# A change to a kernel

A Trainium2 kernel in raw Bass for eight cores. Each change is traced through the code before it is run; then its result is given, and at the end why.

## The inputs

From the reference program:

~~~python
kernel_name = 'mk_conv_preact_d2_conv_nchw128_67c502'
_drawn_inputs = setup_inputs
def setup_inputs(seed: int = 0):
    np.random.seed(seed)
    _w = jnp.asarray
    def _rec_inputs():
        import jax
        import jax.numpy as jnp
        _gk = jax.random.key(seed)
        x = -0.000125 + 0.9999 * jax.random.normal(jax.random.fold_in(_gk, 1), (16, 128, 128, 128), jnp.float32)
        return x
    x = _rec_inputs()
    def _L0_conv_setup():
        import jax, jax.numpy as jnp
        import numpy as np
        key = jax.random.key(seed)
        k1, k2 = jax.random.split(key)
        x = jax.random.normal(k1, (16, 128, 128, 128), dtype=jnp.float32)
        weight = jax.random.normal(k2, (128, 128, 3, 3), dtype=jnp.float32)
        return {'x': x, 'weight': weight}
    _L0_conv_all = _L0_conv_setup()
    _L0_conv_in = {k: v for k, v in _L0_conv_all.items() if k in ('weight', )}
    del _L0_conv_all
    def _L1_conv_setup():
        import jax, jax.numpy as jnp
        import numpy as np
        key = jax.random.key(seed)
        k1, k2 = jax.random.split(key)
        z_e = jax.random.normal(k1, (32, 128, 64, 64), dtype=jnp.float32)
        embedding = jax.random.normal(k2, (512, 128), dtype=jnp.float32)
        return {'z_e': z_e, 'embedding': embedding}
    _L1_conv_all = _L1_conv_setup()
    _L1_conv_in = {k: v for k, v in _L1_conv_all.items() if k in ('embedding', )}
    del _L1_conv_all
    return {
        "x": x,
        "L0_conv_weight": _L0_conv_in["weight"],
        "L1_conv_embedding": _L1_conv_in["embedding"],
    }
def setup_inputs(seed=0):
    import zlib
    import numpy as np
    out = dict(_drawn_inputs(seed))
    spreads = {}
    factors = {}
    for name, (base, spread) in spreads.items():
        noise = np.random.default_rng([zlib.crc32(name.encode()), seed]).standard_normal(out[name].shape)
        drawn = base * np.exp(spread * noise) if base else spread * noise
        out[name] = jnp.asarray(drawn.astype(out[name].dtype))
    for name, factor in factors.items():
        out[name] = (out[name] * factor).astype(out[name].dtype)
    return out
~~~

## The kernel

This version passes the check below.

~~~python
from contextlib import ExitStack
import numpy as np
import concourse.bass as bass
from concourse import mybir
F32 = mybir.dt.float32
F16 = mybir.dt.float16
I32 = mybir.dt.int32
U32 = mybir.dt.uint32
ALU = mybir.AluOpType
ACT = mybir.ActivationFunctionType
AX = mybir.AxisListType
P = 128
CORES = 8
IMGS, H, W = 16 // CORES, 128, 128
CODES = 512
BLOCKS = CODES // P
TAPS = 9
SEGS = 4
KW = 3
PROW = 2
COUPLES = 2 * PROW
ROWS = 4
CH = ROWS * W
TILES = CH // P
CPI = H // ROWS
PPI = CPI // 2
PAIRS = IMGS * PPI
HALO = 2
GROUP = 4
EPS = 1e-5
SLOTS = 2 * TILES
ADDS = (6, 4)
L_VQ = PPI + 2
L_OUT = L_VQ + 1
L_BN = PPI + 1
RING = PAIRS
EARLY = PPI + 2
LOADS = 4
ACT_PAIRS = tuple(range(0, PPI - 2, 2))
BN_PAIRS = [tuple(p for p in range(PPI) if m > 0 or p not in ACT_PAIRS) for m in range(IMGS)]
ACT_SHARE = len(ACT_PAIRS) / PPI
CODE_BUFFERS = 4
PLACES = 4
SCORE_BANKS = 3
SUM_BANKS = 3
FIRST_SUM = 2 * (PAIRS + 1 - L_OUT)
ALL_TILES = PAIRS * SLOTS
ZS = 64.0
WS = 256.0
C_ID, C_GRP = 0, P
C_ALL = 2 * P
SU_EMAX = 3
SU_SCALED = 16
SU_SEGS = SU_SCALED + 3
SU_DONE = SU_SEGS + 2 * KW
CODES_SPLIT = 8 + BLOCKS + TILES
CODES_DONE = CODES_SPLIT + 3 * BLOCKS + 1
GN_DVE = 8
GN_TURN = {(1, 0): 0, (1, 1): 1, (2, 0): 2, (2, 1): 3}
GN_SLOT = {(1, 1): {"means": (PPI - 3, 0), "sums": (PPI - 3, 6), "variance": (PPI - 2, 0), "root": (PPI - 2, 1),
                    "scalars": (PPI - 2, 3)},
           (2, 0): {"sums": (L_VQ - 2, 7), "variance": (L_VQ - 1, 0), "root": (L_VQ - 1, 1),
                    "scalars": (L_VQ - 1, 2)},
           (2, 1): {"sums": (PAIRS, 5), "variance": (PAIRS, 6), "root": (PAIRS, 7), "scalars": (PAIRS + 1, 0)}}
Z_LATE = (L_VQ - 1, 3)
def gn_now(part, t, j):
    for gn, slots in GN_SLOT.items():
        if slots.get(part) == (t, j):
            return gn
    return None
def adds(p, n=0):
    return ADDS[0] * min(p, PPI) + ADDS[1] * max(p - PPI, 0) + n
def constants():
    c = np.zeros((P, C_ALL), np.float32)
    c[:, C_ID:C_ID + P] = np.eye(P)
    c[:, C_GRP:C_GRP + P] = np.kron(np.eye(P // GROUP), np.full((GROUP, GROUP), 1.0 / GROUP))
    return c
def walk(step):
    stages = (("build", -1, PAIRS - 1), ("conv", 0, PAIRS), ("end", 1, PAIRS + 1), ("zb", -1, PAIRS - 2),
              ("vq", L_VQ, PAIRS + L_VQ), ("vq_next", L_VQ - 1, PAIRS + L_VQ - 1),
              ("out", L_OUT, PAIRS + L_OUT), ("out_late", L_OUT + 1, PAIRS + L_OUT + 1))
    for t in range(-1, PAIRS + L_OUT + 1):
        step(t, {stage for stage, lo, hi in stages if lo <= t < hi})
def tile_of(t, j):
    return SLOTS * (t - L_VQ) + j
def in_parts(p, h):
    return not (p + L_VQ > PAIRS or h == 0 or p == 0)
def parts_made(c, step=1):
    return sum(in_parts(n // 2, n % 2) for n in range(c - step, -1, -step))
def program(nc, x, weight, embedding, const, out):
    ctx = ExitStack()
    with ctx:
        def sb(name, shape, dt=F32):
            return ctx.enter_context(nc.sbuf_tensor(name, shape, dt))
        def pb(name, shape, dt=F32):
            return ctx.enter_context(nc.psum_tensor(name, shape, dt))
        def sem(name):
            return ctx.enter_context(nc.semaphore(name))
        ring = sb("ring", [P, RING, COUPLES, 2, W])
        cst = sb("cst", [P, C_ALL])
        id16 = sb("id16", [P, P], F16)
        grp_px = sb("grp_px", [P, P])
        m1 = sb("m1", [P, COUPLES, W])
        wT = sb("wT", [P, 2, SEGS * KW, P], F16)
        eT = sb("eT", [P, 2, CODES], F16)
        eR = sb("eR", [P, 2, BLOCKS, P], F16)
        code_bias = sb("code_bias", [P, CODES])
        zb = [sb(f"zb{k}", [P, 2 * COUPLES + HALO, W + HALO]) for k in range(2)]
        t32 = [sb(f"t32{k}", [P, COUPLES, W + HALO]) for k in range(2)]
        th = sb("th", [P, 2, SEGS, COUPLES, W + HALO], F16)
        junk = sb("junk", [P, 2 * CH], mybir.dt.bfloat16)
        z32v = [sb(f"z32v{h}", [P, CH]) for h in range(2)]
        eT32 = sb("eT32", [P, CODES])
        zv = [sb(f"zv{h}", [P, 2, CH], F16) for h in range(2)]
        scores = [sb(f"scores{q}", [P, CODES]) for q in range(TILES)]
        best = [sb(f"best{q}", [P, 8]) for q in range(TILES)]
        place = [sb(f"place{n}", [P, TILES, 8], U32) for n in range(PLACES)]
        codes = [sb(f"codes{n}", [P, TILES, P]) for n in range(CODE_BUFFERS)]
        bn = [sb(f"bn{m}", [P, 2 * len(BN_PAIRS[m]), 6]) for m in range(IMGS)]
        mix = sb("mix", [P, 8])
        stat = [None, sb("stat1", [P, 2, PPI, 1]), sb("stat2", [P, 2, PAIRS, 1])]
        neg_shift1 = [sb(f"neg_shift1{m}", [P, 1]) for m in range(IMGS)]
        neg_shift2 = [sb(f"neg_shift2{m}", [P, 1]) for m in range(IMGS)]
        gn_ab = [None] + [[sb(f"gn_ab{k}{m}", [P, 3]) for m in range(IMGS)] for k in (1, 2)]
        gt = sb("gt", [P, 16])
        small = sb("small", [P, 16])
        conv_scale = small[:, 0:1]
        code_scale = small[:, 1:2]
        neg_conv_scale = small[:, 3:4]
        conv_unscale = sb("conv_unscale", [P, 1])[:, :]
        def scratch(slot, shape):
            n = int(np.prod(shape))
            names = "abc"[:len(shape)]
            flat = ring[:, slot:slot + 2].rearrange("p s c e w -> p (s c e w)")[:, 0:n]
            return flat.rearrange(f"p ({' '.join(names)}) -> p {' '.join(names)}",
                                  **{k: v for k, v in zip(names[1:], shape[1:])})
        S0 = EARLY
        w_nat = scratch(S0, [P, TAPS])
        w_mid = scratch(S0 + 2, [KW, P])
        w_sum = scratch(S0 + 6, [KW, P])
        w_seg = scratch(S0 + 4, [SEGS * KW, P])
        e_nat = sb("e_nat", [P, BLOCKS, P])[:, :, :]
        e_sc = sb("e_sc", [P, BLOCKS, P])[:, :, :]
        diag = sb("diag", [P, BLOCKS, P])[:, :, :]
        ones = sb("ones", [P, P])[:, :]
        ps_m = [pb(f"ps_m{s}", [P, CH]) for s in range(SEGS)]
        ps_score = [pb(f"ps_score{k}", [P, CODES]) for k in range(SCORE_BANKS)]
        ps_code = pb("ps_code", [P, CH])
        ps_t16 = [ps[:, 0:P // 2].bitcast(F16) for ps in ps_score[1:3]]
        loaded = [sem(f"loaded{n}") for n in range(LOADS)]
        bn_done = sem("bn_done")
        mix_done = sem("mix_done")
        gathered = [sem(f"gathered{n}") for n in range(CODE_BUFFERS)]
        stored = [sem(f"stored{h}") for h in range(2)]
        stat_done = [None, sem("stat1_done"), sem("stat2_done")]
        zb_done = sem("zb_done")
        t32_done = sem("t32_done")
        thi_done = sem("thi_done")
        th_done = [sem(f"th_done{s}") for s in range(SEGS)]
        seg_done = sem("seg_done")
        x1_done = sem("x1_done")
        x_kept = sem("x_kept")
        m1_done = sem("m1_done")
        sum_begun = sem("sum_begun")
        shift_done = sem("shift_done")
        shift2_done = sem("shift2_done")
        shift_pe = sem("shift_pe")
        gn_means = sem("gn_means")
        z32v_done = sem("z32v_done")
        zhv_done = sem("zhv_done")
        zv_done = [sem(f"zv_done{h}") for h in range(2)]
        score_done = sem("score_done")
        best_done = sem("best_done")
        place_done = sem("place_done")
        code_done = sem("code_done")
        out_done = sem("out_done")
        gn_dve = sem("gn_dve")
        gn_pe = sem("gn_pe")
        gn_act = sem("gn_act")
        gn_scaled = sem("gn_scaled")
        gn_ready = [None, sem("gn_ready1"), sem("gn_ready2")]
        in_const, in_w, in_e = sem("in_const"), sem("in_w"), sem("in_e")
        su_dve = sem("su_dve")
        su_pe = sem("su_pe")
        su_pool = sem("su_pool")
        codes_dve = sem("codes_dve")
        codes_pe = sem("codes_pe")
        xp = x.rearrange("b c (k r) w -> c b k (r w)", r=2 * ROWS)
        ov = out.rearrange("b c (k r) w -> c b k (r w)", r=2 * ROWS)
        def pixels(pair):
            return ring[:, pair % RING, :, :, :].rearrange("p c e w -> p (c e w)")
        def slot(pair, h):
            return pixels(pair)[:, h * CH:(h + 1) * CH]
        def rows(pair, e):
            return ring[:, pair % RING, :, e, :]
        def seg_input(p, s):
            i, j, op = ((1, 2, ALU.add), (2, 1, ALU.subtract), (0, 2, ALU.subtract), (3, 1, ALU.subtract))[s]
            d = [zb[p % 2][:, 2 * (n // 2):2 * (n // 2) + 2 * COUPLES, :].rearrange(
                "p (k e) w -> p k e w", e=2)[:, :, n % 2, :] for n in (i, j)]
            return d[0], d[1], op
        def kept_scaled(p):
            return p >= PPI
        def begun_by_pe(y):
            return y == 0
        def couples(ps):
            return ps[:, :].rearrange("p (k w) -> p k w", w=W)
        def sum_bank(y):
            return ps_m[1 + y % SUM_BANKS][:, :] if y >= FIRST_SUM else ps_code[:, :]
        def gn_bank(gn):
            return ps_m[0] if gn == (2, IMGS - 1) else ps_code
        def wait_loaded(eng, p):
            eng.wait_ge(loaded[p % LOADS], 16 * (p // LOADS + 1))
        def wait_gathered(eng, c):
            eng.wait_ge(gathered[c % CODE_BUFFERS], 16 * TILES * (c // CODE_BUFFERS + 1))
        def transform(eng, p, s):
            if s == 0:
                eng.wait_ge(zb_done, 3 * (p + 1))
            if s >= 2:
                eng.wait_ge(th_done[s - 2], p + 1)
            elif p >= 1:
                eng.wait_ge(th_done[s + 2], p)
            a, b, op = seg_input(p, s)
            eng.tensor_tensor(t32[s % 2][:, :, :], a, b, op).then_inc(t32_done, 1)
        def lo(eng, p, s):
            eng.wait_ge(thi_done, SEGS * p + s + 1)
            eng.tensor_tensor(th[:, 1, s, :, :], t32[s % 2][:, :, :], th[:, 0, s, :, :],
                              ALU.subtract).then_inc(th_done[s], 1)
        def lo_vq(eng, p, h):
            eng.wait_ge(zhv_done, parts_made(2 * p + h) + 1)
            eng.tensor_tensor(zv[h][:, 1, :], z32v[h][:, :], zv[h][:, 0, :], ALU.subtract).then_inc(zv_done[h], 1)
        def lo_vq_on_dve(p, h):
            return in_parts(p, h)
        block = ctx.enter_context(nc.Block())
        @block.sync
        def _(sp):
            sp.dma_start(cst[:, :], const).then_inc(in_const, 16)
            sp.dma_start(w_nat.rearrange("p a b -> p (a b)"),
                         weight.rearrange("o c i j -> o (c i j)")).then_inc(in_w, 16)
            sp.dma_start(e_nat, embedding.rearrange("(b k) c -> k b c", k=P)).then_inc(in_e, 16)
            def load(p):
                if p >= LOADS:
                    sp.wait_ge(loaded[p % LOADS], 16 * (p // LOADS))
                sp.dma_start(pixels(p), xp[:, p // PPI, p % PPI, :]).then_inc(loaded[p % LOADS], 16)
            def store(p):
                sp.wait_ge(out_done, 2 * (p + 1))
                if p >= 2:
                    sp.wait_ge(stored[p % 2], 16 * (p // 2))
                sp.dma_start(ov[:, p // PPI, p % PPI, :], pixels(p)).then_inc(stored[p % 2], 16)
            for p in range(EARLY):
                load(p)
            sp.wait_ge(su_dve, SU_DONE)
            for p in range(EARLY, PAIRS):
                load(p)
            for p in range(PAIRS):
                store(p)
            for n in range(2):
                sp.wait_ge(stored[n], 16 * (PAIRS // 2))
        @block.scalar
        def _(act):
            def gn_root(gn):
                act.wait_ge(gn_dve, GN_DVE * GN_TURN[gn] + 3)
                nc.scalar.activation(gt[:, 6:7], gt[:, 5:6], ACT.Sqrt, scale=-1.0).then_inc(gn_act, 1)
            def stats1(p):
                i = ACT_PAIRS.index(p)
                for n in range(2):
                    if i > 0 or n == 1:
                        act.wait_ge(stat_done[1], 2 * i + n)
                    nc.scalar.activation(junk[:, :], pixels(p), (ACT.Identity, ACT.Square)[n],
                                         bias=neg_shift1[0][:, :], accum_out=stat[1][:, n, i, :]
                                         ).then_inc(stat_done[1], 1)
            def stats2(p, n):
                act.wait_ge(x1_done, adds(p + 1))
                if n == 0 and p % PPI == 0:
                    act.wait_ge(shift2_done, p // PPI + 1)
                if p > 0 or n == 1:
                    act.wait_ge(stat_done[2], 2 * p + n)
                else:
                    act.wait_ge(stat_done[1], 2 * len(ACT_PAIRS))
                nc.scalar.activation(junk[:, :], pixels(p), (ACT.Identity, ACT.Square)[n],
                                     bias=neg_shift2[p // PPI][:, :], accum_out=stat[2][:, n, p, :],
                                     scale=conv_scale if kept_scaled(p) else 1.0
                                     ).then_inc(stat_done[2], 1)
            def scalars(k, m):
                return dict(bias=gn_ab[k][m][:, 1:2], scale=gn_ab[k][m][:, 0:1])
            def z_conv(p):
                m, first = p // PPI, p % PPI == 0
                if first:
                    act.wait_ge(gn_ready[1], m + 1)
                if p >= 1:
                    act.wait_ge(zb_done, 3 * p)
                if p >= 2:
                    act.wait_ge(t32_done, SEGS * (p - 1))
                if first:
                    last = ring[:, (p + PPI - 1) % RING, COUPLES - 1, :, :]
                    nc.scalar.activation(zb[p % 2][:, 0:HALO, HALO:], last, ACT.Identity,
                                         **scalars(1, m)).then_inc(zb_done, 1)
                else:
                    nc.scalar.copy(zb[p % 2][:, 0:HALO, :], zb[(p - 1) % 2][:, 2 * COUPLES:, :]).then_inc(zb_done, 1)
                if p > 0:
                    act.wait_ge(zb_done, 3 * p + 1)
                    nc.scalar.activation(zb[p % 2][:, HALO:, HALO:],
                                         pixels(p).rearrange("p (r w) -> p r w", w=W), ACT.Identity,
                                         **scalars(1, m)).then_inc(zb_done, 1)
                act.wait_ge(zb_done, 3 * p + 2)
                r0 = 0 if first else HALO
                nc.scalar.copy(zb[p % 2][:, r0:, 0:HALO], zb[p % 2][:, r0:, W:]).then_inc(zb_done, 1)
            def hi(p, s):
                n = SEGS * p + s
                act.wait_ge(t32_done, n + 1)
                if p >= 1:
                    act.wait_ge(seg_done, n - SEGS + 1)
                nc.scalar.copy(th[:, 0, s, :, :], t32[s % 2][:, :, :]).then_inc(thi_done, 1)
            def z_vq(p, h):
                c, m = 2 * p + h, p // PPI
                act.wait_ge(gn_ready[2], m + 1)
                act.wait_ge(gn_scaled, m + 1)
                if c >= 2 and in_parts(p - 1, h):
                    act.wait_ge(zv_done[h], parts_made(c, 2))
                elif c >= 2:
                    act.wait_ge(score_done, TILES * (c - 1))
                unit = 2 if kept_scaled(p) else 0
                nc.scalar.activation(z32v[h][:, :], slot(p, h), ACT.Identity, bias=gn_ab[2][m][:, 1:2],
                                     scale=gn_ab[2][m][:, unit:unit + 1]).then_inc(z32v_done, 1)
            def hi_vq(p, h):
                c = 2 * p + h
                if c >= 2:
                    act.wait_ge(score_done, TILES * (c - 1))
                act.wait_ge(z32v_done, c + 1)
                nc.scalar.copy(zv[h][:, 0, :], z32v[h][:, :]).then_inc(zhv_done, 1)
            def keep_x(p, e):
                act.wait_ge(x1_done, adds(p - 1, 3 + e if kept_scaled(p - 1) else 5 + e))
                nc.scalar.mul(couples(ps_m[2 + e]), rows(p, e), conv_unscale).then_inc(x_kept, 1)
            def keep_m1(p):
                act.wait_ge(seg_done, SEGS * p + 1)
                if kept_scaled(p - 1):
                    act.wait_ge(x1_done, adds(p - 1, 2))
                nc.scalar.copy(m1[:, :, :], couples(ps_m[0])).then_inc(m1_done, 1)
            def begin_sum(y):
                if y < FIRST_SUM:
                    act.wait_ge(out_done, y)
                elif y < FIRST_SUM + SUM_BANKS:
                    act.wait_ge(x1_done, adds(PAIRS))
                else:
                    act.wait_ge(out_done, y - SUM_BANKS + 1)
                nc.scalar.mul(sum_bank(y), slot(y // 2, y % 2),
                              conv_scale if kept_scaled(y // 2) else 1.0).then_inc(sum_begun, 1)
            def keep_sum(y):
                act.wait_ge(code_done, y + 1)
                nc.scalar.copy(slot(y // 2, y % 2), sum_bank(y)).then_inc(out_done, 1)
            def step(t, on):
                z_late = t == Z_LATE[0]
                if t == -1:
                    z_conv(0)
                for j in range(SLOTS):
                    if j == 1 and "out_late" in on:
                        keep_sum(2 * (t - 1 - L_OUT) + 1)
                    if j == 1 and "conv" in on and kept_scaled(t):
                        keep_x(t, 1)
                    if j == 2 and "conv" in on and kept_scaled(t):
                        keep_m1(t)
                    if j == 7 and "build" in on and kept_scaled(t + 1):
                        keep_x(t + 1, 0)
                    if j in (1, 3) and "end" in on:
                        stats2(t - 1, j // 2)
                    if j in (3, 7) and "out" in on and not begun_by_pe(2 * (t - L_OUT) + j // 4):
                        begin_sum(2 * (t - L_OUT) + j // 4)
                    if j in (2, 3, 5, 7) and "build" in on:
                        hi(t + 1, {2: 0, 3: 1, 5: 2, 7: 3}[j])
                    if j == (7 if t == -1 else 4) and "zb" in on:
                        z_conv(t + 2)
                    if gn_now("root", t, j) is not None:
                        gn_root(gn_now("root", t, j))
                    if "vq_next" in on:
                        for h in range(2):
                            if j == (Z_LATE[1] if z_late else 2 + 4 * h):
                                z_vq(t + 1 - L_VQ, h)
                                if in_parts(t + 1 - L_VQ, h):
                                    hi_vq(t + 1 - L_VQ, h)
                    if j == 5 and "out" in on:
                        keep_sum(2 * (t - L_OUT))
            act.wait_ge(in_const, 16)
            act.wait_ge(shift_pe, 1)
            nc.scalar.mul(neg_shift1[0][:, :], ps_code[:, 0:1], -1.0).then_inc(shift_done, 1)
            act.wait_ge(shift_done, 1)
            for p in ACT_PAIRS:
                wait_loaded(act, p)
                stats1(p)
            gn_root((1, 0))
            walk(step)
        @block.gpsimd
        def _(pool):
            pool.wait_ge(su_dve, SU_EMAX)
            nc.gpsimd.partition_all_reduce(small[:, 9:10], small[:, 8:9], P,
                                           bass.bass_isa.ReduceOp.max).then_inc(su_pool, 1)
            def gather(i):
                c, q = i // TILES, i % TILES
                pool.wait_ge(place_done, i + 1)
                if c >= CODE_BUFFERS and q == 0:
                    pool.wait_ge(code_done, c - CODE_BUFFERS + 1)
                nc.gpsimd.indirect_dma_start(
                    codes[c % CODE_BUFFERS][:, q, :], None, embedding,
                    bass.IndirectOffsetOnAxis(ap=place[c % PLACES][:, q, 0:1], axis=0)
                    ).then_inc(gathered[c % CODE_BUFFERS], 16)
            def step(t, on):
                z_late = t == Z_LATE[0]
                for j in range(SLOTS):
                    if 0 <= tile_of(t, j) - 2 < ALL_TILES:
                        gather(tile_of(t, j) - 2)
                    if j == 0 and "conv" in on and t < L_VQ:
                        lo(pool, t, 3)
                    if j == 1 and t == -1:
                        pool.wait_ge(t32_done, 1)
                    turns = (0, 2, 4, 6) if "vq" in on else (1, 2, 4, 6)
                    if j in turns and "build" in on and (t, j) != (-1, 1):
                        transform(pool, t + 1, turns.index(j))
            walk(step)
        @block.tensor
        def _(pe):
            def group_shift(m):
                wait_loaded(pe, m * PPI)
                if m > 0:
                    pe.wait_ge(gn_ready[1], m)
                nc.tensor.matmul(ps_code[:, 4 * m:4 * m + 1], cst[:, C_GRP:C_GRP + P], pixels(m * PPI)[:, 0:1],
                                 start=True, stop=True).then_inc(shift_pe, 1)
            pe.wait_ge(in_const, 16)
            group_shift(0)
            pe.wait_ge(su_dve, SU_SEGS)
            for n in range(KW):
                for s in range(SEGS):
                    mm = nc.tensor.transpose(ps_m[n][:, s * P:(s + 1) * P], w_seg[:, SEGS * n + s, :],
                                             cst[:, C_ID:C_ID + P])
                mm.then_inc(su_pe, 1)
            pe.wait_ge(su_dve, SU_DONE)
            def turn_codes(b):
                pe.wait_ge(codes_dve, CODES_SPLIT + 3 * b)
                if b == BLOCKS:
                    for n in range(BLOCKS):
                        mm = nc.tensor.matmul(ps_score[0][:, n * P:(n + 1) * P], ones, diag[:, n, :],
                                              start=True, stop=True)
                    mm.then_inc(codes_pe, 1)
                    return
                for part in range(2):
                    nc.tensor.transpose(ps_t16[part], eR[:, part, b, :], id16[:, :]).then_inc(codes_pe, 1)
                nc.tensor.transpose(ps_score[0][:, b * P:(b + 1) * P], e_sc[:, b, :],
                                    cst[:, C_ID:C_ID + P]).then_inc(codes_pe, 1)
            def gn_sums(gn):
                n, m = gn
                if n == 1:
                    pe.wait_ge(gn_means, GN_TURN[gn] + 1)
                    mm = nc.tensor.matmul(gn_bank(gn)[:, 0:2], cst[:, C_GRP:C_GRP + P], gt[:, 2:4],
                                          start=True, stop=True)
                else:
                    pe.wait_ge(stat_done[2], 2 * PPI * (m + 1))
                    if gn_bank(gn) is ps_m[0]:
                        pe.wait_ge(m1_done, PPI)
                    mm = nc.tensor.matmul(gn_bank(gn)[:, 0:2 * PPI].rearrange("p (n k) -> p n k", k=PPI), grp_px[:, :],
                                          stat[2][:, :, m * PPI:(m + 1) * PPI, 0], start=True, stop=True)
                mm.then_inc(gn_pe, 1)
            products = [(j, wp, 0) for j in range(KW) for wp in range(2)] + [(j, 0, 1) for j in range(KW)]
            def segment(p, s, part):
                if part == 1:
                    pe.wait_ge(th_done[s], p + 1)
                else:
                    pe.wait_ge(thi_done, SEGS * p + s + 1)
                    if s >= 2 and kept_scaled(p):
                        pe.wait_ge(x_kept, 2 * (p - PPI) + s - 1)
                    elif s == 0 and p >= 1 and kept_scaled(p - 1):
                        pe.wait_ge(m1_done, p - PPI)
                    elif p >= 1:
                        pe.wait_ge(x1_done, adds(p - 1, ((2, 4, 5, 6), (0, 2))[kept_scaled(p - 1)][s]))
                for n in (range(2 * KW), range(2 * KW, len(products)))[part]:
                    j, wp, zp = products[n]
                    mm = nc.tensor.matmul(couples(ps_m[s]), wT[:, wp, KW * s + j, :],
                                          th[:, zp, s, :, HALO - j:HALO - j + W],
                                          start=(n == 0 and not (s >= 2 and kept_scaled(p))),
                                          stop=(n == len(products) - 1),
                                          skip_group_check=(s >= 2 and kept_scaled(p)))
                if part:
                    mm.then_inc(seg_done, 1)
            def score(i):
                c, q = i // TILES, i % TILES
                if i == 0:
                    pe.wait_ge(codes_dve, CODES_DONE)
                if q == 0 and in_parts(c // 2, c % 2):
                    pe.wait_ge(zv_done[c % 2], parts_made(c, 2) + 1)
                elif q == 0:
                    pe.wait_ge(z32v_done, c + 1)
                if i >= SCORE_BANKS:
                    pe.wait_ge(best_done, i - SCORE_BANKS + 1)
                tile = slice(q * P, (q + 1) * P)
                ps = ps_score[i % SCORE_BANKS][:, :]
                if not in_parts(c // 2, c % 2):
                    nc.tensor.matmul(ps, z32v[c % 2][:, tile], eT32[:, :], start=True, stop=True).then_inc(score_done, 1)
                    return
                z = zv[c % 2]
                nc.tensor.matmul(ps, z[:, 0, tile], eT[:, 0, :], start=True, stop=False)
                nc.tensor.matmul(ps, z[:, 0, tile], eT[:, 1, :], start=False, stop=False)
                nc.tensor.matmul(ps, z[:, 1, tile], eT[:, 0, :],
                                 start=False, stop=True).then_inc(score_done, 1)
            def begin_sum(y):
                nc.tensor.matmul(sum_bank(y), cst[:, C_ID:C_ID + P],
                                 slot(y // 2, y % 2), start=True, stop=False)
            def add_codes(y):
                if not begun_by_pe(y):
                    pe.wait_ge(sum_begun, y)
                wait_gathered(pe, y)
                for n in range(TILES):
                    mm = nc.tensor.matmul(sum_bank(y)[:, n * P:(n + 1) * P], codes[y % CODE_BUFFERS][:, n, :],
                                          cst[:, C_ID:C_ID + P], start=False, stop=(n == TILES - 1),
                                          skip_group_check=not begun_by_pe(y))
                mm.then_inc(code_done, 1)
            def step(t, on):
                for j in range(SLOTS):
                    if "conv" in on and t == L_VQ:
                        segment(t, j // 2, j % 2)
                    if "vq" in on:
                        score(tile_of(t, j))
                    if "out_late" in on and j == 1:
                        add_codes(2 * (t - 1 - L_OUT) + 1)
                    if "out" in on and j in (3, 7) and begun_by_pe(2 * (t - L_OUT) + j // 4):
                        begin_sum(2 * (t - L_OUT) + j // 4)
                    if "out" in on and j == 5:
                        add_codes(2 * (t - L_OUT))
                    if "conv" in on and t != L_VQ:
                        segment(t, j // 2, j % 2)
                    if gn_now("sums", t, j) is not None:
                        gn_sums(gn_now("sums", t, j))
                if 1 <= t <= BLOCKS + 1:
                    turn_codes(t - 1)
            def keep_busy(n):
                for _ in range(n):
                    nc.tensor.matmul(ps_m[3][:, :], wT[:, 0, 0, :], wT[:, 0, 0:TILES, :].rearrange("p a b -> p (a b)"),
                                     start=True, stop=True)
            wait_loaded(pe, PPI - 2)
            keep_busy(6)
            gn_sums((1, 0))
            keep_busy(9)
            group_shift(1)
            walk(step)
        @block.vector
        def _(dve):
            v = nc.vector
            links = [0]
            def bn_stats(p, h):
                m = p // PPI
                wait_loaded(dve, p)
                v.bn_stats(bn[m][:, 2 * BN_PAIRS[m].index(p % PPI) + h, :], slot(p, h)
                           ).then_inc(bn_done, 1)
            def bn_pair(p):
                for h in range(2):
                    bn_stats(p, h)
            def mix_sums():
                n = len(ACT_PAIRS)
                dve.wait_ge(stat_done[1], 2 * n)
                v.tensor_reduce(mix[:, 0:2], stat[1][:, :, 0:n, 0], AX.X, ALU.add).then_inc(mix_done, 1)
                dve.wait_ge(mix_done, 1)
                v.tensor_scalar(mix[:, 2:4], mix[:, 0:2], 1.0 / (H * W), None, ALU.mult).then_inc(mix_done, 1)
            def link(ins):
                links[0] += 1
                ins.then_inc(su_dve, 1)
                dve.wait_ge(su_dve, links[0])
            def scale_embedding():
                dve.wait_ge(in_const, 16)
                v.tensor_scalar(e_sc, e_nat, small[:, 7:8], None, ALU.mult).then_inc(codes_dve, 1)
                dve.wait_ge(codes_dve, 1)
                v.tensor_copy(eR[:, 0], e_sc).then_inc(codes_dve, 1)
                v.tensor_tensor(e_nat, e_sc, e_sc, ALU.mult).then_inc(codes_dve, 1)
                dve.wait_ge(codes_dve, 3)
                v.tensor_tensor(eR[:, 1], e_sc, eR[:, 0], ALU.subtract).then_inc(codes_dve, 1)
                v.tensor_reduce(small[:, 12:16], e_nat, AX.X, ALU.add).then_inc(codes_dve, 1)
                dve.wait_ge(codes_dve, 5)
                for b in range(BLOCKS):
                    v.tensor_scalar(diag[:, b, :], cst[:, C_ID:C_ID + P], small[:, 12 + b:13 + b],
                                    None, ALU.mult).then_inc(codes_dve, 1)
                v.memset(ones, 1.0).then_inc(codes_dve, 1)
                v.tensor_copy(id16[:, :], cst[:, C_ID:C_ID + P]).then_inc(codes_dve, 1)
                v.tensor_scalar(grp_px[:, :], cst[:, C_GRP:C_GRP + P], 1.0 / (H * W), None,
                                ALU.mult).then_inc(codes_dve, 1)
                for k in range(TILES):
                    v.memset(best[k][:, :], 3.0e38).then_inc(codes_dve, 1)
                dve.wait_ge(codes_dve, CODES_SPLIT)
            dve.wait_ge(in_w, 16)
            link(v.tensor_reduce(small[:, 4:5], w_nat.rearrange("p a b -> p (a b)"), AX.X, ALU.max,
                                 apply_absolute_value=True))
            dve.wait_ge(in_e, 16)
            link(v.tensor_reduce(small[:, 5:6], e_nat.rearrange("p a b -> p (a b)"), AX.X, ALU.max,
                                 apply_absolute_value=True))
            link(v.tensor_copy(small[:, 8:9], small[:, 5:6]))
            assert links[0] == SU_EMAX
            dve.wait_ge(su_pool, 1)
            link(v.tensor_copy(small[:, 5:6], small[:, 9:10]))
            link(v.tensor_scalar(small[:, 4:6], small[:, 4:6], 2.0 ** -80, 2.0 ** 80, ALU.max, ALU.min))
            link(v.tensor_scalar(small[:, 10:12].bitcast(I32), small[:, 4:6].bitcast(I32), 0x7F800000,
                                 None, ALU.bitwise_and))
            link(v.reciprocal(small[:, 6:8], small[:, 10:12]))
            link(v.tensor_scalar(small[:, 6:8], small[:, 6:8], WS, None, ALU.mult))
            link(v.tensor_scalar(conv_scale, small[:, 10:11], 1.0 / (WS * ZS), None, ALU.mult))
            link(v.tensor_scalar(neg_conv_scale, conv_scale, -1.0, None, ALU.mult))
            link(v.reciprocal(conv_unscale, conv_scale))
            link(v.tensor_scalar(code_scale, small[:, 11:12], 1.0 / WS, None, ALU.mult))
            link(v.tensor_scalar(small[:, 2:3], small[:, 11:12], -0.5 * ZS / WS, None, ALU.mult))
            taps = w_nat.rearrange("p c t -> p t c")
            f0, f1, f2 = (taps[:, KW * i:KW * i + KW, :] for i in (2, 1, 0))
            seg = [w_seg[:, KW * s:KW * s + KW, :] for s in range(SEGS)]
            v.tensor_scalar(seg[2], f0, small[:, 6:7], None, ALU.mult).then_inc(su_dve, 1)
            v.tensor_scalar(seg[3], f2, small[:, 6:7], None, ALU.mult).then_inc(su_dve, 1)
            v.tensor_scalar(w_mid, f1, small[:, 6:7], 0.5, ALU.mult, ALU.mult).then_inc(su_dve, 1)
            dve.wait_ge(su_dve, SU_SCALED)
            v.tensor_tensor(w_sum, seg[2], seg[3], ALU.add).then_inc(su_dve, 1)
            dve.wait_ge(su_dve, SU_SCALED + 1)
            v.scalar_tensor_tensor(seg[0], w_sum, 0.5, w_mid, ALU.mult, ALU.add).then_inc(su_dve, 1)
            v.scalar_tensor_tensor(seg[1], w_sum, 0.5, w_mid, ALU.mult, ALU.subtract).then_inc(su_dve, 1)
            for p in BN_PAIRS[0][:2]:
                for h in range(2):
                    bn_stats(p, h)
            for part in range(2):
                for n in range(KW):
                    turned = ps_m[n][:, :].rearrange("p (s o) -> p s o", o=P)
                    w_hi, w_lo = (wT[:, k, SEGS * n:SEGS * (n + 1), :] for k in range(2))
                    if part == 0:
                        dve.wait_ge(su_pe, n + 1)
                        v.tensor_copy(w_hi, turned).then_inc(su_dve, 1)
                    else:
                        dve.wait_ge(su_dve, SU_SEGS + n + 1)
                        v.tensor_tensor(w_lo, turned, w_hi, ALU.subtract).then_inc(su_dve, 1)
            for p in BN_PAIRS[0][2:5]:
                for h in range(2):
                    bn_stats(p, h)
            scale_embedding()
            for p in BN_PAIRS[0][5:-1]:
                for h in range(2):
                    bn_stats(p, h)
            mix_sums()
            for h in range(2):
                bn_stats(BN_PAIRS[0][-1], h)
            def keep_codes(b):
                for part in range(3 if b < BLOCKS else 1):
                    dve.wait_ge(codes_pe, 3 * b + part + 1)
                    if part == 2:
                        v.tensor_copy(eT32[:, b * P:(b + 1) * P], ps_score[0][:, b * P:(b + 1) * P]).then_inc(codes_dve, 1)
                    elif b < BLOCKS:
                        v.tensor_copy(eT[:, part, b * P:(b + 1) * P], ps_t16[part]).then_inc(codes_dve, 1)
                    else:
                        v.tensor_scalar(code_bias[:, :], ps_score[0][:, :], small[:, 2:3], None,
                                        ALU.mult).then_inc(codes_dve, 1)
            def gn_part(gn, part):
                k, m = gn
                base = GN_DVE * GN_TURN[gn]
                def col(n):
                    return gt[:, n:n + 1]
                def after(n):
                    dve.wait_ge(gn_dve, base + n)
                if part == "means":
                    dve.wait_ge(bn_done, 2 * sum(len(BN_PAIRS[n]) for n in range(m + 1)))
                    dve.wait_ge(shift_done, m + 1)
                    v.bn_aggr(mix[:, 4:6], bn[m][:, :, :]).then_inc(mix_done, 1)
                    dve.wait_ge(mix_done, 3 + 3 * m)
                    first = gt[:, 2:4] if m > 0 else mix[:, 6:8]
                    v.tensor_tensor(first[:, 0:1], mix[:, 4:5], neg_shift1[m][:, :], ALU.add).then_inc(mix_done, 1)
                    dve.wait_ge(mix_done, 4 + 3 * m)
                    square = v.scalar_tensor_tensor(first[:, 1:2], first[:, 0:1], first[:, 0:1], mix[:, 5:6],
                                                    ALU.mult, ALU.add)
                    if m > 0:
                        square.then_inc(gn_means, 1)
                    else:
                        square.then_inc(mix_done, 1)
                        dve.wait_ge(mix_done, 5)
                        v.scalar_tensor_tensor(gt[:, 2:4], mix[:, 6:8], 1.0 - ACT_SHARE, mix[:, 2:4],
                                               ALU.mult, ALU.add).then_inc(gn_means, 1)
                elif part == "variance":
                    sums = gn_bank(gn)
                    dve.wait_ge(gn_pe, GN_TURN[gn] + 1)
                    if k == 1:
                        v.tensor_copy(gt[:, 0:2], sums[:, 0:2]).then_inc(gn_dve, 1)
                    else:
                        v.tensor_reduce(gt[:, 0:2], sums[:, 0:2 * PPI].rearrange("p (n k) -> p n k", k=PPI),
                                        AX.X, ALU.add).then_inc(gn_dve, 1)
                    after(1)
                    v.scalar_tensor_tensor(col(4), col(0), col(0), col(1), ALU.mult,
                                           ALU.subtract).then_inc(gn_dve, 1)
                    after(2)
                    v.tensor_scalar(col(5), col(4), 0.0, EPS, ALU.min, ALU.subtract).then_inc(gn_dve, 1)
                    shift = neg_shift1[m] if k == 1 else neg_shift2[m]
                    v.scalar_tensor_tensor(col(10), col(0), -1.0, shift[:, :], ALU.mult,
                                           ALU.add).then_inc(gn_dve, 1)
                else:
                    if k == 1:
                        after(4)
                        v.tensor_copy(neg_shift2[m][:, :], col(10)).then_inc(shift2_done, 1)
                    dve.wait_ge(gn_act, GN_TURN[gn] + 1)
                    v.reciprocal(col(7), col(6)).then_inc(gn_dve, 1)
                    after(5)
                    v.scalar_tensor_tensor(col(8), col(7), col(5), col(7), ALU.mult, ALU.mult).then_inc(gn_dve, 1)
                    after(6)
                    v.tensor_scalar(col(9), col(8), 0.5, 1.5, ALU.mult, ALU.add).then_inc(gn_dve, 1)
                    after(7)
                    v.scalar_tensor_tensor(gn_ab[k][m][:, 0:1], col(9), ZS, col(7), ALU.mult,
                                           ALU.mult).then_inc(gn_dve, 1)
                    after(8)
                    v.tensor_tensor(gn_ab[k][m][:, 1:2], col(10), gn_ab[k][m][:, 0:1], ALU.mult
                                    ).then_inc(gn_ready[k], 1)
                    if k == 2:
                        v.tensor_scalar(gn_ab[k][m][:, 2:3], gn_ab[k][m][:, 0:1], conv_scale, None,
                                        ALU.mult).then_inc(gn_scaled, 1)
            def z_rows_0():
                dve.wait_ge(gn_ready[1], 1)
                v.tensor_scalar(zb[0][:, HALO:, HALO:], pixels(0).rearrange("p (r w) -> p r w", w=W),
                                gn_ab[1][0][:, 0:1], gn_ab[1][0][:, 1:2], ALU.mult, ALU.add).then_inc(zb_done, 1)
            def top(i):
                c, q = i // TILES, i % TILES
                dve.wait_ge(score_done, i + 1)
                if c >= 1:
                    dve.wait_ge(place_done, i - TILES + 1)
                if i == 0:
                    dve.wait_ge(codes_dve, CODES_DONE)
                v.tensor_tensor_reduce(scores[q][:, :], ps_score[i % SCORE_BANKS][:, :],
                                       code_bias[:, :], 1.0, -3.0e38, ALU.add, ALU.max,
                                       best[q][:, 0:1]).then_inc(best_done, 1)
            def find(i):
                c, q = i // TILES, i % TILES
                dve.wait_ge(best_done, i + 1)
                if q == 0 and c >= PLACES:
                    wait_gathered(dve, c - PLACES)
                v.max_index(place[c % PLACES][:, q, :], best[q][:, :],
                            scores[q][:, :]).then_inc(place_done, 1)
            def add(p, s, e, turn):
                dve.wait_ge(seg_done, SEGS * p + s + 1)
                if turn > 2:
                    dve.wait_ge(x1_done, adds(p, turn - 2))
                v.scalar_tensor_tensor(rows(p, e), couples(ps_m[s]),
                                       neg_conv_scale if e == 1 and s == 1 else conv_scale, rows(p, e),
                                       ALU.mult, ALU.add).then_inc(x1_done, 1)
            def add_middle(p, e):
                dve.wait_ge(seg_done, SEGS * p + 2)
                dve.wait_ge(m1_done, p - PPI + 1)
                dve.wait_ge(x_kept, 2 * (p - PPI) + 1 + e)
                v.tensor_tensor(rows(p, e), m1[:, :, :], couples(ps_m[1]), (ALU.add, ALU.subtract)[e]
                                ).then_inc(x1_done, 1)
            def add_edge(p, e):
                dve.wait_ge(seg_done, SEGS * p + 3 + e)
                dve.wait_ge(x1_done, adds(p, 1 + e))
                v.tensor_tensor(rows(p, e), rows(p, e), couples(ps_m[2 + e]), ALU.add).then_inc(x1_done, 1)
            def step(t, on):
                for j in range(SLOTS):
                    i = tile_of(t, j)
                    if "vq" in on:
                        top(i)
                    if 0 <= i - 1 < ALL_TILES:
                        find(i - 1)
                    if j == 0 and "end" in on:
                        add_edge(t - 1, 1) if kept_scaled(t - 1) else add(t - 1, 3, 1, 6)
                    if j == 2 and "conv" in on and not kept_scaled(t):
                        add(t, 0, 0, 1)
                        add(t, 0, 1, 2)
                    if j == 4 and "conv" in on and kept_scaled(t):
                        add_middle(t, 0)
                        add_middle(t, 1)
                    if j == 4 and "conv" in on and not kept_scaled(t):
                        add(t, 1, 0, 3)
                        add(t, 1, 1, 4)
                    if j == 6 and "conv" in on:
                        add_edge(t, 0) if kept_scaled(t) else add(t, 2, 0, 5)
                    if j in (3, 5, 7) and "build" in on:
                        lo(dve, t + 1, (j - 3) // 2)
                    if j == 1 and "conv" in on and t >= L_VQ:
                        lo(dve, t, 3)
                    if j == 1 and t >= 0 and t + L_BN + 2 < PAIRS:
                        bn_pair(t + L_BN + 2)
                    if j == 7 and "vq_next" in on and lo_vq_on_dve(t + 1 - L_VQ, 1):
                        lo_vq(dve, t + 1 - L_VQ, 1)
                    for part in ("means", "variance", "scalars"):
                        if gn_now(part, t, j) is not None:
                            gn_part(gn_now(part, t, j), part)
                    if t == -1 and j == 0:
                        z_rows_0()
                        transform(dve, 0, 0)
                    if t == -1 and j in (3, 5, 7):
                        bn_pair(PPI + (j - 3) // 2)
                if t == 0:
                    dve.wait_ge(shift_pe, IMGS)
                    v.tensor_scalar(neg_shift1[1][:, :], ps_code[:, 4:5], -1.0, None, ALU.mult).then_inc(shift_done, 1)
                if 1 <= t <= BLOCKS + 1:
                    keep_codes(t - 1)
            for part in ("means", "variance", "scalars"):
                gn_part((1, 0), part)
            walk(step)
def kernel(x, L0_conv_weight, L1_conv_embedding):
    import concourse.bacc as bacc
    from concourse.bass_utils import run_bass_kernel_spmd
    nc = bacc.Bacc("TRN2", target_bir_lowering=False, num_devices=1)
    args = [nc.dram_tensor(f"in_{name}", shape, F32, kind="ExternalInput").ap()
            for name, shape in (("x", (IMGS,) + tuple(x.shape[1:])), ("weight", L0_conv_weight.shape),
                                ("embedding", L1_conv_embedding.shape), ("const", (P, C_ALL)))]
    args.append(nc.dram_tensor("out_0", (IMGS,) + tuple(x.shape[1:]), F32, kind="ExternalOutput").ap())
    program(nc, *args)
    x = np.asarray(x)
    shared = {"in_weight": np.ascontiguousarray(L0_conv_weight),
              "in_embedding": np.ascontiguousarray(L1_conv_embedding), "in_const": constants()}
    in_maps = [dict(shared, in_x=np.ascontiguousarray(x[IMGS * c:IMGS * (c + 1)]))
               for c in range(CORES)]
    r = run_bass_kernel_spmd(nc, in_maps, core_ids=list(range(CORES)))
    return np.concatenate([r.results[c]["out_0"] for c in range(CORES)], axis=0)
~~~

## The check

Each version is built for the chip and then run in the instruction-level simulator with its race detector on. The run must end, and the outputs must be finite and agree with the reference within bounds. A version can fail by a data race, a semaphore race, a deadlock, NaN or inf, wrong values, a read of memory that it has not written, or a refusal by the build. The simulator fills memory that was never written with NaN and refuses most reads of bytes that still belong to an earlier tile. The race detector takes semaphore waits and drains, with what follows from them, as order. Queue order serves between TensorE's matmuls and transposes, except in the row-tile case below; on another engine it does not order a compute instruction's write after an earlier compute instruction's read, whatever the distance. It also counts as data races, when nothing orders them, two engines on one PSUM bank and 32-partition quadrant, reads included; two matmuls from different row tiles of one tiling mode into one bank and quadrant; and two Pool instructions in which different Q7 cores both read or both write the same 16 partitions, the cores being counted from each operand's start partition. A wait on an engine's compute instruction covers its earlier compute instructions. Most reads of SBUF or PSUM bytes last written under another tensor's name are refused, padding included.

## Change 1, to the kernel above

~~~diff
--- before.py
+++ after.py
@@ -174,6 +174,10 @@
         place_done = sem("place_done")
         code_done = sem("code_done")
         out_done = sem("out_done")
+        last_gathered = [sem(f"last_gathered{q}") for q in range(TILES)]
+        last_codes = sem("last_codes")
+        last_kept = sem("last_kept")
+        last_stored = sem("last_stored")
         gn_dve = sem("gn_dve")
         gn_pe = sem("gn_pe")
         gn_act = sem("gn_act")
@@ -251,10 +255,18 @@
             sp.wait_ge(su_dve, SU_DONE)
             for p in range(EARLY, PAIRS):
                 load(p)
-            for p in range(PAIRS):
+            for p in range(PAIRS - 1):
                 store(p)
+            last = ov[:, (PAIRS - 1) // PPI, (PAIRS - 1) % PPI, :]
+            sp.wait_ge(out_done, 2 * PAIRS - 1)
+            sp.dma_start(last[:, 0:CH], slot(PAIRS - 1, 0)).then_inc(last_stored, 16)
             for n in range(2):
-                sp.wait_ge(stored[n], 16 * (PAIRS // 2))
+                sp.wait_ge(last_kept, n + 1)
+                sp.dma_start(last[:, CH + n * CH // 2:CH + (n + 1) * CH // 2],
+                             slot(PAIRS - 1, 1)[:, n * CH // 2:(n + 1) * CH // 2]).then_inc(last_stored, 16)
+            for n in range(2):
+                sp.wait_ge(stored[n], 16 * ((PAIRS - n) // 2))
+            sp.wait_ge(last_stored, 3 * 16)
         @block.scalar
         def _(act):
             def gn_root(gn):
@@ -345,6 +357,12 @@
                 nc.scalar.mul(sum_bank(y), slot(y // 2, y % 2),
                               conv_scale if kept_scaled(y // 2) else 1.0).then_inc(sum_begun, 1)
             def keep_sum(y):
+                if y == 2 * PAIRS - 1:
+                    act.wait_ge(last_codes, 1)
+                    for n in range(2):
+                        half = slice(n * CH // 2, (n + 1) * CH // 2)
+                        nc.scalar.copy(slot(y // 2, y % 2)[:, half], sum_bank(y)[:, half]).then_inc(last_kept, 1)
+                    return
                 act.wait_ge(code_done, y + 1)
                 nc.scalar.copy(slot(y // 2, y % 2), sum_bank(y)).then_inc(out_done, 1)
             def step(t, on):
@@ -400,7 +418,7 @@
                 nc.gpsimd.indirect_dma_start(
                     codes[c % CODE_BUFFERS][:, q, :], None, embedding,
                     bass.IndirectOffsetOnAxis(ap=place[c % PLACES][:, q, 0:1], axis=0)
-                    ).then_inc(gathered[c % CODE_BUFFERS], 16)
+                    ).then_inc(last_gathered[q] if c == 2 * PAIRS - 1 else gathered[c % CODE_BUFFERS], 16)
             def step(t, on):
                 z_late = t == Z_LATE[0]
                 for j in range(SLOTS):
@@ -503,12 +521,19 @@
             def add_codes(y):
                 if not begun_by_pe(y):
                     pe.wait_ge(sum_begun, y)
-                wait_gathered(pe, y)
+                last = y == 2 * PAIRS - 1
+                if not last:
+                    wait_gathered(pe, y)
                 for n in range(TILES):
+                    if last:
+                        pe.wait_ge(last_gathered[n], 16)
                     mm = nc.tensor.matmul(sum_bank(y)[:, n * P:(n + 1) * P], codes[y % CODE_BUFFERS][:, n, :],
                                           cst[:, C_ID:C_ID + P], start=False, stop=(n == TILES - 1),
                                           skip_group_check=not begun_by_pe(y))
-                mm.then_inc(code_done, 1)
+                    if last and n == TILES - 1:
+                        mm.then_inc(last_codes, 1)
+                if not last:
+                    mm.then_inc(code_done, 1)
             def step(t, on):
                 for j in range(SLOTS):
                     if "conv" in on and t == L_VQ:
~~~

### Trace

Step 1. The hunks in order.
- Semaphores: four `last_gathered`, plus `last_codes`, `last_kept` and `last_stored`, seven in all.
- Sync block: `store(p)` now covers p = 0..30. Pair 31 is stored by three DMAs, from `slot(31, 0)` and from two halves of `slot(31, 1)`. The final waits on `stored` change, and one on `last_stored` is added.
- Scalar block: `keep_sum(63)` waits on `last_codes`, makes two half copies and increments `last_kept`, not `out_done`.
- Pool block: the gathers of c = 63 increment `last_gathered[q]`, not `gathered[3]`.
- Tensor block: `add_codes(63)` waits per tile and increments `last_codes`, not `code_done`.

Step 2. Constants. H = 128 and ROWS = 4 give CPI = 32, PPI = 16, PAIRS = 32. Then L_VQ = 18, L_OUT = 19, CH = 512, TILES = 4, and FIRST_SUM = 2 * (33 - 19) = 28. The last half index is y = 2 * PAIRS - 1 = 63. The kernel already declares about 60 semaphores. Seven more stay far below the 256 of a NeuronCore.

Step 3. Does anything still wait for an increment that has been taken away? There are three such counters besides `stored[1]`, which step 4 takes.
- `code_done` now ends at 63. Its waiters are `keep_sum(y)` with y + 1, whose largest y on that path is now 62 (value 63), and `gather`, with c - 4 + 1 = 60 at c = 63. Both are met.
- `out_done` now ends at 63. `begin_sum(63)` asks for y - SUM_BANKS + 1 = 61. `store(30)` asks for 62. The new Sync wait asks for 2 * PAIRS - 1 = 63. All are reached.
- `gathered[3]` loses its sixteenth round. `find` at c = 63 calls `wait_gathered(dve, 59)`, which is 16 * 4 * (59 // 4 + 1) = 960. The rounds c = 3, 7, ..., 59 are fifteen, each of 64, giving 960. `add_codes(59)` needs the same 960. The only wait for 1024 was that of `add_codes(63)`, now skipped by `if not last`.

Step 4. The final Sync waits. `stored[0]` gets p = 0, 2, ..., 30, sixteen stores, 256. The wait is 16 * ((32 - 0) // 2) = 256. `stored[1]` gets p = 1, 3, ..., 29, fifteen stores, 240. The wait is 16 * (31 // 2) = 240. `last_stored` gets three DMAs of 16 and is awaited at 48. Could partial increments of different DMAs meet that wait early? The Trainium skill's DMA page warns of this when a wait names less than the full sum of what is in flight. Here 48 is the whole sum, so it is met only when all three have landed, and no intermediate value is awaited.

Step 5. Gathers of c = 63. At q = 0..3 each DMA adds 16 to its own `last_gathered[q]`, and nothing else increments those. Each waits `place_done` at i + 1 for i = 252..255. At q = 0 there is also `code_done` >= 60, so `add_codes(59)` has finished with `codes[3]`. The later three are issued by the same queue after that wait has passed. The expression picks q in 0..3 and the list has TILES = 4 entries, so every index exists.

Step 6. `add_codes(63)` on TensorE. It waits `sum_begun` >= 63. `begin_sum` runs for y = 1..63, y = 0 being begun by the PE, so the 63rd increment is that of y = 63. Then at n = 0 it waits `last_gathered[0]` >= 16 and reads `codes[3][:, 0, :]`. The other gathers may be in flight, but they write `codes[3][:, 1..3, :]`, other bytes. n = 1, 2, 3 go likewise. No matmul reads a tile before its own wait at 16, which by the DMA page is the full count. The third and fourth tiles do not depend on this engine making progress, since their gathers wait for place results and for code_done 60, already given. No cycle arises.

Step 7. Is accumulation altered? The operands are still `start=False`, `stop` at n = 3, `skip_group_check=True`, into columns 0..511 of `sum_bank(63)` = `ps_m[1 + 63 % 3]` = `ps_m[1]`. No PE instruction with `start=True` is placed between them, so the bits stay as before. The waits between matmuls do not touch PSUM.

Step 8. Could ACT read the bank while TensorE still writes it? The half copies look as if the first might go ahead after two tiles. But both follow `act.wait_ge(last_codes, 1)`, and the increment is attached only under `if last and n == TILES - 1`. A wait on that matmul covers n = 0..2, since matmuls complete in order. Neither engine overlaps on `ps_m[1]`. PE has nothing after `add_codes(63)` at t = 51, the last trip of `range(-1, 52)`. DVE's last reads of `ps_m[1]` belong to the convolution and precede `begin_sum` via `x1_done`.

Step 9. ACT overwrites `slot(31, 1)`. Earlier readers are `begin_sum(63)`, `z_vq(31, 1)` and `stats2(31, n)`, all on ACT, where queue order does not order a write after a read. The chain does: `begin_sum(63)` increments `sum_begun`, PE waits 63, then increments `last_codes`, which ACT awaits. That wait covers the older ACT instructions too. The score matmuls read `z32v`, not the ring. The two copies write columns 0..255 and 256..511, disjoint, and neither reads what the other writes.

Step 10. Sync's reads. `slot(31, 0)` is written by `keep_sum(62)`, the 63rd `out_done` increment, and Sync waits 63. For n = 0, `last_kept` >= 1 covers columns 0..255; for n = 1, 2 covers 256..511. Only ACT increments `last_kept`, in order. The second copy may run while the first half is stored, on other bytes.

Step 11. Output coverage. `last` is `ov[:, 1, 15, :]`, shape [128, 1024]. The targets are 0:512, then 512 + 0 : 512 + 256, then 512 + 256 : 512 + 512. `n * CH // 2` evaluates as 0, 256, 512. Source shapes are [128, 512], [128, 256] and [128, 256], all fp32. The three cover the pair once with no overlap, and pairs 0..30 are stored as before.

Step 12. Operand legality. ACT copies fp32 PSUM [128, 256] to SBUF, starting at byte offset 0 or 1024 of the bank, aligned. The DMAs go from SBUF to DRAM with contiguous 1 or 2 KiB rows. `slot` and `sum_bank` return access patterns, which the passing style slices further, as in `sum_bank(y)[:, n * P:(n + 1) * P]`. No new buffer exists, and by steps 6, 8 and 10 the bytes that the new instructions read are written before they are read.

Step 13. Weighing. No count, region or order fails in the printed lines. The riskiest new access is ACT's read of half a bank in `keep_sum(63)`, closed by `last_codes` being raised only by the fourth matmul. Next is the PE's read of individual gathered tiles, closed by one semaphore per tile at its full 16. The forecast is that the version passes.

Verdict before the run: it passes the check (chance of passing: 95 in 100).

### Result

The version passed the check. It also gave the right result on a Trainium2 chip.

## Why change 1 passed

A near version failed with a data race:

~~~text
PsumBankConflict: PSUM bank conflict (core 0): Activation READ(ps_m1) and the earlier PE WRITE(ps_m1) both use PSUM bank 1, partitions 0-31, and nothing orders them: the earlier instruction is PE instruction #1825 and engine Activation is only synchronized with PE instructions through #1824.
Prior Instruction I-5801 :  PE Matmult wait:S[last_gathered2]>=16 out=[dt.float32@ps_m1_set+256:[[512, 128], [1, 128]]] in=[dt.float32@cst_set:[[256, 128], [1, 128]], dt.float32@codes3_set+256:[[512, 128], [1, 128]]] start_tensor_calc=False stop_tensor_calc=False tile_size=(128, 128) tile_position=(0, 0) 
[cut]
~~~

From that version to this one:

~~~diff
--- before.py
+++ after.py
@@ -359,7 +359,7 @@
             def keep_sum(y):
                 if y == 2 * PAIRS - 1:
+                    act.wait_ge(last_codes, 1)
                     for n in range(2):
                         half = slice(n * CH // 2, (n + 1) * CH // 2)
-                        act.wait_ge(last_codes, n + 1)
                         nc.scalar.copy(slot(y // 2, y % 2)[:, half], sum_bank(y)[:, half]).then_inc(last_kept, 1)
                     return
@@ -531,5 +531,5 @@
                                           cst[:, C_ID:C_ID + P], start=False, stop=(n == TILES - 1),
                                           skip_group_check=not begun_by_pe(y))
-                    if last and n % 2 == 1:
+                    if last and n == TILES - 1:
                         mm.then_inc(last_codes, 1)
                 if not last:
~~~

The easiest break is in the final half sum. `keep_sum(63)` reads `sum_bank(63)`, which is `ps_m[1]`, in two halves, while `add_codes(63)` fills the same bank tile by tile as the gathers land. Disjoint columns do not help: the PSUM page's rule, which the message also applies, is that two engines on one bank and quadrant need an order, reads included.

Here `act.wait_ge(last_codes, 1)` stands before both copies. The only increment sits under `if last and n == TILES - 1`, on the fourth matmul. Matmuls complete in program order, so that wait covers all four.

The near version incremented at `n % 2 == 1` and waited `n + 1` inside the loop. Its first copy could start after tile n = 1, with tiles 2 and 3 still to come. The message shows this: a PE write to `ps_m1` at +256, waiting on `last_gathered2`, is tile n = 2. It is PE instruction #1825, while Activation was synchronized only through #1824, likely tile n = 1. Both differing places are needed. An increment left at n = 1 would let a wait for 1 pass early (not run).

The result on the chip was right too.

The trace in hindsight. Step 8 decided it, naming the increment on the fourth matmul and in-order completion. Step 9 is false in "all on ACT": DVE also reads `slot(31, 1)`, in `bn_pair(31)` and in `add_edge` of pair 31, and writes it in `add_middle` and `add_edge`. Its list of ACT readers is also short: `z_conv(31)`, the halo copy of `z_conv(16)` and `keep_x(31, e)` read that slot too, all earlier on ACT and covered by the same chain. Those are closed by `act.wait_ge(x1_done, adds(PAIRS))` at `begin_sum(28)`, and for `bn_stats` by its place earlier on DVE. Step 2's "about 60 semaphores" is 53, and 60 with the seven new ones. The other counts hold: 960, 256, 240, 48, 63. The pass settles for the checker the doubts on slicing and on the removed increments.

To carry over. When a PSUM bank's evacuation is split into halves, check that the reader's first wait covers the last write by any other engine to that whole bank and quadrant, not only to the columns being read, unless each later write itself waits for the read before it.
